# A change to a kernel

A Trainium2 kernel in raw Bass. Each change is traced through the code before it is run; then its result is given, and at the end why.

## The inputs

From the reference program:

~~~python
kernel_name = 'mk_xattn_ffn_d2_seqx_r8_8b6f01'
~~~

The reference program's inputs, by name, type and shape:

~~~text
x: float32 [4, 256, 512]
ctx_1024: float32 [4, 64, 128]
_lenS2: int32 [4]
mask_SxS2_ff0: float32 [256, 64]
L0_ffn_gate_q: int32 [1792, 512]
L0_ffn_gate_s: float32 [1792, 4]
L0_ffn_up_q: int32 [1792, 512]
L0_ffn_up_s: float32 [1792, 4]
L0_ffn_down_q: int32 [512, 1792]
L0_ffn_down_s: float32 [512, 14]
L1_xattn_L_sy: float32 [64, 64]
L1_xattn_L_gy_w: float32 [64, 128]
L1_xattn_L_gy_b: float32 [64]
L1_xattn_L_yy_w: float32 [512, 64]
L1_xattn_L_yy_b: float32 [512]
L1_xattn_L_ys: float32 [256, 512]
L1_xattn_L_ss: float32 [256, 64]
L1_xattn_L_gs_w: float32 [256, 128]
L1_xattn_L_gs_b: float32 [256]
L1_xattn_Wa_s: float32 [64, 64]
L1_xattn_Wa_h: float32 [64, 128]
L1_xattn_ba: float32 [64]
L1_xattn_conv_w: float32 [10, 1, 101]
L1_xattn_Wa_f: float32 [64, 10]
L1_xattn_va: float32 [64]
L1_ffn_gate_w: float32 [16, 512]
L1_ffn_u: float32 [896, 512]
L1_ffn_g: float32 [896, 512]
L1_ffn_d: float32 [512, 896]
~~~

## The kernel

This version passes the check below. Parts that the changes do not touch are left out, as marked.

~~~python
from contextlib import ExitStack
import numpy as np
import concourse.bass as bass
from concourse import mybir
ALU = mybir.AluOpType
ACT = mybir.ActivationFunctionType
F32 = mybir.dt.float32
F16 = mybir.dt.float16
BF16 = mybir.dt.bfloat16
I32 = mybir.dt.int32
U32 = mybir.dt.uint32
AX = mybir.AxisListType
P = 128
B, S, H = 4, 256, 512
T, D = 64, 128
NCH = 2
CL = S // NCH
KT = H // P
HEADS, HD = 32, 16
I0, IT0 = 1792, 14
NE, EI = 16, 56
I1, IT1 = NE * EI, NE * EI // P
WSCALE = 256.0
J = 64
KW = 101
FCH = 10
TH = T // 2
# ... lines 28 to 68 left out
def build(nc, a, out):
    with ExitStack() as ctx:
        def sb(name, shape, dt=F32):
            return ctx.enter_context(nc.sbuf_tensor(name, shape, dt))
# ... lines 73 to 75 left out
        xn = sb("xn", [P, 2, H])
        xT = sb("xT", [P, KT, B * CL])
# ... lines 78 to 80 left out
        vareps = sb("vareps", [P, 1])
# ... lines 82 to 89 left out
        wbig = sb("wbig", [P, 2 * KT * I0 + IT0 * H])
        sscale = sb("sscale", [P, 2, I0])
        interT = sb("interT", [P, IT0, B * CL])
        tanh_sb = sb("tanh_sb", [P, 2, 512])
        act_sb = sb("act_sb", [P, 2, 512])
# ... lines 95 to 98 left out
        ident = sb("ident", [P, P])
# ... lines 100 to 107 left out
        lsyT = sb("lsyT", [J, J])
# ... lines 109 to 125 left out
        hy = sb("hy", [P, 2, J])
# ... lines 127 to 147 left out
        ex = sb("ex", [P, 2, 8])
        rinv = sb("rinv", [P, 2, B])
# ... lines 150 to 153 left out
        sh = sb("sh", [J, B], F16)
        sl = sb("sl", [J, B], F16)
        qv = krep[:, 0, :, :].rearrange("p b t -> p (b t)").rearrange("p (i b t) -> p i b t", i=2, b=B)
        tfi = sb("tfi", [J, 8])
        xs = sb("xs", [J, 2, 12])
        ab = sb("ab", [J, 8])
# ... lines 160 to 171 stand in the diff
        shist = reuse[0:J, S * 8:S * 12].rearrange("p (l b) -> p l b", b=B)
        uT = reuse[0:J + 1, S * 12:S * 12 + B * CL].rearrange("p (b l) -> p b l", b=B)
        def in_tiles(ap, k):
            return ap.rearrange("p (k o) -> p k o", k=k)
        rin_free = rin[:].rearrange("p l b -> p (l b)").rearrange("p (g n) -> p g n", g=4)
        scores = [interT[:, 0:4, :], rin_free]
# ... lines 178 to 182 left out
        ahist2 = ahist.rearrange("p (i two) b -> p i two b", two=2)
        shist2 = shist.rearrange("p (i two) b -> p i two b", two=2)
        rin2 = rin[:].rearrange("p (i two) b -> p i two b", two=2)
        bank = [ctx.enter_context(nc.psum_tensor(f"bank{i}", [P, 512], F32)) for i in range(8)]
        nw = KT * I0
        words = wbig[:].bitcast(F16).rearrange("p (n two) -> p two n", two=2)
        wg, wu, wd = [[in_tiles(words[:, part, lo:hi], k) for part in (1, 0)]
                      for lo, hi, k in ((0, nw, KT), (nw, 2 * nw, KT), (2 * nw, 2 * nw + IT0 * H, IT0))]
# ... lines 191 to 202 stand in the diff
            product_ready high_ready low_ready low_odd xl_ready act_ready ih_ready gu_done th_done inter_done down_done x_added
            rec_done rin_ready
            vbd_zero setup_v setup_mm setup_ps setup_cp setup_a mask_ready scale_ready
# ... lines 206 to 212 stand in the diff
        x_in = [sem(f"s_x{i}") for i in range(2)]
        block = ctx.enter_context(nc.Block())
        SETUP = 25
        DPART = [(0, 3), (3, 6), (6, 9), (9, 12), (12, 14)]
        LAST = 8 + len(DPART) - 1
        STEPS = 10
        def weight_slice(n):
            if n < 8:
                lo, size = n * I0, I0
            else:
                i0, i1 = DPART[n - 8]
                lo, size = 2 * nw + i0 * H, (i1 - i0) * H
# ... lines 225 to 235 left out
        def chunk_steps(c, tile_steps):
            tiles = [tile_steps(c * B + b) for b in range(B)]
            for b in range(B):
                for j in range(STEPS):
                    if c == 0 and b > 0 and j < STEPS // 2:
                        continue
                    next(tiles[b])
                    yield
                    if c == 0 and b + 1 < B and j >= STEPS // 2:
                        next(tiles[b + 1])
                        yield
        @block.sync
        def _(sp):
# ... lines 249 to 283 left out
            for h in range(2):
                small_loads.append((ba2[h * J:(h + 1) * J, :], a["ba"]))
                small_loads.append((va2[h * J:(h + 1) * J, :], a["va"]))
                small_loads.append((wasT[:, h * J:(h + 1) * J], a["WasT"]))
                small_loads.append((lens2[h:h + 1, :], a["lens"].rearrange("b o -> o b")))
            assert len(small_loads) == SETUP
            for dst, src in small_loads:
                sp.dma_start(dst, src).then_inc(s["setup_in"], 16)
# ... lines 292 to 304 stand in the diff
        def _(pool):
            nc.gpsimd.memset(vbd[:], 0.0).then_inc(s["pchain"], 1)
            nc.gpsimd.memset(onesb[:], 1.0)
# ... lines 308 to 312 left out
            def rstd_of(n):
                pool.wait_ge(s["mv_ready"], n + 1)
                nc.gpsimd.tensor_scalar(vareps[:], mv[:, n % 2, 1:2], EPS, None, ALU.add).then_inc(s["vareps_ready"], 1)
                pool.wait_ge(s["vareps_ready"], n + 1)
                nc.gpsimd.tensor_tensor(rstd[:, n % 2, :], vareps[:], minus_half[:], ALU.pow).then_inc(s["rstd_ready"], 1)
            pool.wait_ge(s["attn_in"], 16 * 12)
            def low_part(n):
                product, _, high, low = weight_slice(n)
# ... lines 321 to 330 left out
            def attention(k):
# ... lines 332 to 340 left out
                for g in range(4):
# ... lines 342 to 344 left out
                    yield
                yield
            rstd_of(0)
            for _ in chunk_steps(0, attention):
                pass
# ... lines 350 to 357 stand in the diff
                            next(other, None)
# ... lines 359 to 365 stand in the diff
            nc.gpsimd.tensor_scalar(lssT[:, 0:J], lssT[:, 0:J], 0.5, None, ALU.mult)
            nc.gpsimd.tensor_scalar(lssT[:, 2 * J:4 * J], lssT[:, 2 * J:4 * J], 0.5, None, ALU.mult)
            nc.gpsimd.tensor_scalar(lsyT[:], lsyT[:], 0.5, None, ALU.mult)
            nc.gpsimd.tensor_scalar(wasT[:], wasT[:], 0.5, None, ALU.mult)
            nc.gpsimd.tensor_scalar(lgsT[:, J:2 * J], lgsT[:, J:2 * J], 2.0, None, ALU.mult).then_inc(s["scale_ready"], 1)
            nc.gpsimd.memset(xs[:], 0.0)
            nc.gpsimd.memset(s2[:], 0.0).then_inc(s["s_ready"], 1)
# ... lines 373 to 377 left out
            nc.gpsimd.memset(uT[J:J + 1, :, :], 1.0).then_inc(s["pchain"], 1)
            pool.wait_ge(s["pchain"], 4)
            nc.gpsimd.tensor_copy(vah[0:J, 0, :], va2[0:J, 0:1].broadcast_to([J, TH]))
            nc.gpsimd.tensor_copy(vae[0:J, 0, :], va2[0:J, 0:1].broadcast_to([J, B])).then_inc(s["pchain"], 1)
            pool.wait_ge(s["pchain"], 5)
            nc.gpsimd.tensor_copy(vah[J:P, 1, :], va2[J:P, 0:1].broadcast_to([J, TH]))
# ... lines 384 to 401 stand in the diff
        def _(dve):
            chain = [0]
            def link(ins):
                chain[0] += 1
                ins.then_inc(s["chain"], 1)
                dve.wait_ge(s["chain"], chain[0])
            def layernorm(n, k):
                if n >= 2:
                    dve.wait_ge(s["tr_done"], n - 1)
                q = n % 2
                link(nc.vector.bn_stats(stats[:, q, :], x_sb[:, k, :]))
                nc.vector.bn_aggr(mv[:, q, :], stats[:, q, :]).then_inc(s["mv_ready"], 1)
                dve.wait_ge(s["rstd_ready"], n + 1)
                nc.vector.tensor_scalar(xn[:, q, :], x_sb[:, k, :], mv[:, q, 0:1], rstd[:, q, 0:1],
                                        ALU.subtract, ALU.mult).then_inc(s["ln_ready"], 1)
            def dequantise(n):
                product, integers, _, _ = weight_slice(n)
# ... lines 419 to 421 left out
            def low_part(n):
                product, _, high, low = weight_slice(n)
# ... lines 424 to 429 left out
            def attention(k):
# ... lines 431 to 462 left out
                nc.vector.tensor_tensor(x_sb[:, k, :], x_sb[:, k, :], otmp, ALU.add).then_inc(s["attn_done"], 1)
                dve.wait_ge(s["attn_done"], k + 1)
                yield
            def swiglu(base, tiles, expert_weights, other=None):
                for it in range(tiles):
                    n = base + it
                    if other is not None:
                        for _ in range(3):
                            next(other, None)
                    dve.wait_ge(s["th_done"], n + 1)
                    q = n % 2
# ... lines 474 to 485 stand in the diff
                added[0] += 1
                nc.vector.scalar_tensor_tensor(x_sb[:, k, :], bk[:], scale, x_sb[:, k, :], ALU.mult, ALU.add).then_inc(s["x_added"], 1)
                dve.wait_ge(s["x_added"], added[0])
            dve.wait_ge(x_in[0], 16)
            layernorm(0, 0)
# ... lines 491 to 545 left out
            with dve.Fori(0, S // 2) as i:
                for par in range(2):
# ... lines 548 to 566 left out
                    nc.vector.tensor_tensor(by_half(ahn[:]), by_half(bank[7][:, 0:8]), norm, ALU.mult).then_inc(s["ahn_ready"], 1)
                    dve.wait_ge(s["prod_ready"], l + 1)
                    nc.vector.tensor_tensor(gat[:], g1[:], rs[:], ALU.add).then_inc(s["g_ready"], 1)
                    dve.wait_ge(s["ahn_ready"], l + 1)
                    spread(0).then_inc(s["q0_ready"], 1)
                    dve.wait_ge(s["kept"], l + 1)
                    spread(1).then_inc(s["q1_ready"], 1)
                    dve.wait_ge(s["tg_ready"], l + 1)
                    nc.vector.scalar_tensor_tensor(ab[:], tfi[:], 1.0, xs[:, par, 0:8], ALU.add, ALU.mult).then_inc(s["ab_ready"], 1)
                    dve.wait_ge(s["ab_ready"], l + 1)
                    nc.vector.scalar_tensor_tensor(xs[:, 1 - par, 0:4], ab[:, 0:4], 0.5, ab[:, 4:8], ALU.mult, ALU.add).then_inc(s["c_ready"], 1)
                    dve.wait_ge(s["tc_ready"], l + 1)
                    nc.vector.scalar_tensor_tensor(s2[:, 1 - par, :], xs[:, par, 8:12], 1.0, tc_sb[:], ALU.add, ALU.mult).then_inc(s["s_ready"], 1)
# ... lines 580 to 620 stand in the diff
                nc.scalar.activation(high, product, ACT.Copy).then_inc(s["high_ready"], 1)
            def attention(k):
                c, b = divmod(k, B)
                n = ln_of(k)
                act.wait_ge(s["tr_done"], n + 1)
                if b > 0:
                    act.wait_ge(s["score_done"], KT * k)
                nc.scalar.activation(xT_tile[c],
                                     attention_bank(k, 0, n)[:].rearrange("p (k t) -> p k t", k=KT), ACT.Copy).then_inc(s["xT_ready"], 1)
                yield
                sc = scores_of(k)
                for kt in range(KT):
                    act.wait_ge(s["sub_done"], k * KT + kt + 1)
                    nc.scalar.activation(sc[:, kt, :], sc[:, kt, :], ACT.Exp).then_inc(s["exp_done"], 1)
                    yield
                for g in range(4):
# ... lines 637 to 640 left out
                    nc.scalar.activation(pT[c][:, n % 2, :], attention_bank(k, 2, n)[:], ACT.Copy).then_inc(s["pt_copied"], 1)
                    for n in slices_at(k, g):
                        high_part(n)
                    yield
                yield
            def hidden_high(n, it):
# ... lines 647 to 653 stand in the diff
                        for _ in range(3):
# ... lines 655 to 667 stand in the diff
            def gates_input(c, b):
                k = c * B + b
                n = 4 * B + k
                act.wait_ge(s["tr_done"], n + 1)
                if k >= 2:
                    act.wait_ge(s["rec_done"], k - 1)
                nc.scalar.activation(xT_rec[k % 2], bank[n % 2][:].rearrange("p (k t) -> p k t", k=KT), ACT.Copy).then_inc(s["xT_ready"], 1)
                yield
                act.wait_ge(s["rec_done"], k + 1)
                for gp in range(2):
                    last = nc.scalar.activation(rin[:, c * CL:(c + 1) * CL, gp * B + b:gp * B + b + 1],
                                                bank[(6 if c == 0 else 2) + b % 2][:, gp * CL:(gp + 1) * CL].unsqueeze(2), ACT.Identity,
                                                bias=gbias[:, gp:gp + 1], scale=gscale[:, gp:gp + 1])
                last.then_inc(s["rin_ready"], 1)
                yield
            def between():
                for b in range(B):
                    yield from gates_input(0, b)
                act.wait_ge(s["setup_mm"], 1)
                act.wait_ge(s["setup_in"], 16 * SETUP)
                nc.scalar.activation(u_sb[:], bank[7][0:KW, 0:J], ACT.Copy)
                nc.scalar.activation(enc[:], bank[7][:, J:J + P], ACT.Identity, bias=ba2[:, 0:1])
                nc.scalar.activation(hy[:], bank[7][:, J + P:J + 2 * P].rearrange("p (h g) -> p h g", h=2), ACT.Copy)
                nc.scalar.activation(hg[:], bank[6][:].rearrange("p (h g) -> p h g", h=2), ACT.Copy).then_inc(s["setup_cp"], 1)
                yield
                act.wait_ge(s["setup_mm"], 2)
                nc.scalar.activation(uh[:], bank[6][:, 0:256].rearrange("p (h g) -> p h g", h=2), ACT.Copy).then_inc(s["setup_cp"], 1)
                yield
# ... lines 696 to 701 left out
            for gp in range(2):
                last = nc.scalar.activation(gbias[:, gp:gp + 1], gbias[:, gp:gp + 1], ACT.Copy, scale=gscale[:, gp:gp + 1])
# ... lines 704 to 709 left out
            with act.Fori(0, S // 2) as i:
                for par in range(2):
                    l = i * 2 + par
                    act.wait_ge(s["pre_done"], l + 1)
                    nc.scalar.activation(th_hi, bank[par][:, 0:P], ACT.Tanh).then_inc(s["th_s"], 1)
                    nc.scalar.activation(th, bank[par][:, 0:P], ACT.Tanh).then_inc(s["th_full"], 1)
                    act.wait_ge(s["et_done"], l + 1)
                    act.wait_ge(s["mx_ready"], l + 1)
                    nc.scalar.activation(eh[:], bank[3][:, 0:8], ACT.Exp, bias=nmx[:, 0:1]).then_inc(s["eh_ready"], 1)
                    nc.scalar.activation(ex[:, par, :], bank[3][:, 0:8], ACT.Exp, bias=nmx[:, 0:1]).then_inc(s["ex_ready"], 1)
                    act.wait_ge(s["g_ready"], l + 1)
                    nc.scalar.activation(xs[:, par, 4:12], gat[J:P, :], ACT.Tanh, scale=0.5)
                    nc.scalar.activation(tfi[:], gat[0:J, :], ACT.Tanh, scale=0.5).then_inc(s["tg_ready"], 1)
# ... lines 723 to 746 stand in the diff
            def transposes(n):
                pe.wait_ge(s["ln_ready"], n + 1)
                if n >= 2:
                    pe.wait_ge(s["xT_ready"], n - 1)
                for kt in range(KT):
                    last = nc.tensor.transpose(bank[n % 2][:, kt * P:(kt + 1) * P], xn[:, n % 2, kt * P:(kt + 1) * P], ident[:])
                last.then_inc(s["tr_done"], 1)
            def attention(k):
                c, b = divmod(k, B)
                n_ln = ln_of(k)
                pe.wait_ge(s["ln_ready"], n_ln + 1)
                if n_ln >= 2:
                    pe.wait_ge(s["xT_ready"], n_ln - 1)
                for kt in range(KT):
                    last = nc.tensor.transpose(attention_bank(k, 0, n_ln)[:, kt * P:(kt + 1) * P], xn[:, n_ln % 2, kt * P:(kt + 1) * P], ident[:])
# ... lines 762 to 773 left out
                for g in range(5):
                    if g < 4:
# ... lines 776 to 781 left out
                        for j in range(4):
                            last = nc.tensor.transpose(attention_bank(k, 2, n)[:, j * P:(j + 1) * P], sc[:, g, j * P:(j + 1) * P], ident[:])
                        last.then_inc(s["pt_done"], 1)
                    if g >= 1:
# ... lines 786 to 789 left out
                        for j in range(4):
                            p = 4 * (g - 1) + j
                            last = mm(bank[6 + p // 8][:, (p % 8) * 34:(p % 8) * 34 + 34], pT[c][:, n % 2, j * P:(j + 1) * P],
# ... lines 793 to 823 stand in the diff
                transposes(n)
            def gates_input(c, b):
                k = c * B + b
                transposes(4 * B + k)
                yield
                pe.wait_ge(s["xT_ready"], 4 * B + k + 1)
                if c == 0 and b == 0:
                    pe.wait_ge(s["rec_in"], 48)
                    pe.wait_ge(s["x_added"], B)
                if b >= 2:
                    pe.wait_ge(s["rin_ready"], k - 1)
                for gp in range(2):
                    for kt in range(KT):
                        last = mm(bank[(6 if c == 0 else 2) + b % 2][:, gp * CL:(gp + 1) * CL], lys[:, kt, gp * P:(gp + 1) * P],
# ... lines 838 to 840 left out
            def between():
                for b in range(B):
                    yield from gates_input(0, b)
                pe.wait_ge(s["setup_in"], 16 * SETUP)
                pe.wait_ge(s["scale_ready"], 1)
                pe.wait_ge(s["rin_ready"], B)
                mm(bank[7][0:KW, 0:J], convw[:], wafT[:], start=True, stop=True)
                for h in range(2):
                    mm(bank[7][h * J:(h + 1) * J, J:J + P], wahT[:], ctxT[:, h, :], start=True, stop=True)
                    mm(bank[7][:, J + P + h * J:J + P + (h + 1) * J], ctxT[:, h, :], lgyT[:], start=True, stop=True)
                    last = mm(bank[6][:, h * 256:(h + 1) * 256], ctxT[:, h, :], lgsT[:], start=True, stop=True)
                last.then_inc(s["setup_mm"], 1)
                yield
                pe.wait_ge(s["setup_cp"], 1)
                for hi in range(2):
                    for ho in range(2):
# ... lines 857 to 883 stand in the diff
                input_transposes(B + b, b)
# ... lines 885 to 906 stand in the diff
            pe.wait_ge(s["part_ready"], 4)
            pe.wait_ge(s["hist_done"], 4)
            def masks():
                mm(bank[2][:, 0:T], bsel[:], maskb[:], start=True, stop=False, skip_group_check=True)
                mm(bank[3][:, 0:8], etl[:], etr[:], start=True, stop=False, skip_group_check=True)
# ... lines 912 to 916 left out
            with pe.Fori(0, S // 2) as i:
                for par in range(2):
# ... lines 919 to 923 left out
                    for gp in range(2):
                        for j, st in ((0, sh), (1, sh), (2, sh), (0, sl), (1, sl)):
                            last = mm(bank[6][:, 4 * gp:4 * gp + 4], lss3[:, j, gp * P:(gp + 1) * P], st[:],
# ... lines 927 to 941 left out
                    def gates(parts, e, first, final):
                        for gp in range(2):
                            for j in parts:
                                for h in range(2):
                                    ins = mm(bank[4][:, 4 * gp:4 * gp + 4], hg3[:, j, h, gp * P:(gp + 1) * P], e[:, 4 * h:4 * h + 4],
# ... lines 947 to 952 left out
                    for h in range(2):
                        last = mm(bank[5][:, 8:12], onesb[:], el[:, 4 * h:4 * h + 4], start=False, stop=True, skip_group_check=True)
                    last.then_inc(s["sum_done"], 1)
# ... lines 956 to 958 left out
                    mm(bank[7][:, 0:8], fwd[:, 0, :], el[:], start=False, stop=True).then_inc(s["ah_done"], 1)
                    masks()
                    context_part(1 - par)
                    for h in range(2):
                        pe.wait_ge(s[f"q{h}_ready"], l + 1)
                        mm(bank[1 - par][:, 0:P], uh[:, h, :], qv[:, h, :, :], start=False, stop=False, skip_group_check=True)
            pe.wait_ge(s["hist_done"], S + 4)
# ... lines 966 to 1000 stand in the diff
    i = {k: np.asarray(v) for k, v in inputs.items()}
    ctx = i["ctx_1024"]
    perm = np.concatenate([np.arange(q * J, (q + 1) * J) for q in (1, 2, 0, 3)])
# ... lines 1004 to 1028 left out
~~~

## The check

Each version is built for the chip and then run in the instruction-level simulator with its race detector on. The run must end, and the outputs must be finite and agree with the reference within bounds. A version can fail by a data race, a semaphore race, a deadlock, NaN or inf, wrong values, a read of memory that it has not written, or a refusal by the build. The simulator fills memory that was never written with NaN and refuses most reads of bytes that still belong to an earlier tile. The race detector takes semaphore waits and drains, with what follows from them, as order. Queue order serves between TensorE's matmuls and transposes, except in the row-tile case below; on another engine it does not order a compute instruction's write after an earlier compute instruction's read, whatever the distance. It also counts as data races, when nothing orders them, two engines on one PSUM bank and 32-partition quadrant, reads included; two matmuls from different row tiles of one tiling mode into one bank and quadrant; and two Pool instructions in which different Q7 cores both read or both write the same 16 partitions, the cores being counted from each operand's start partition. A wait on an engine's compute instruction covers its earlier compute instructions. Most reads of SBUF or PSUM bytes last written under another tensor's name are refused, padding included.

## Change 1, to the kernel above

~~~diff
--- before.py
+++ after.py
@@ -160,12 +160,6 @@
         tc_sb = sb("tc_sb", [J, B])
         s2 = sb("s2", [J, 2, B])
         gwT = sb("gwT", [P, KT, NE])
-        probs = sb("probs", [P, 2, NE])
-        top8 = sb("top8", [P, 2, 8])
-        idx8 = sb("idx8", [P, 2, 8], U32)
-        idxf = sb("idxf", [P, 2, 2])
-        small = sb("small", [P, 2, 4])
-        wsel = sb("wsel", [P, 2, 2, NE])
         iota = sb("iota", [P, NE])
         reuse = sscale[:].rearrange("p a b -> p (a b)")
         ahist = reuse[:, 0:S * 8].rearrange("p (l b) -> p l b", b=8)
@@ -191,12 +185,37 @@
         x_part = [in_tiles(xT[:].rearrange("p k t -> p (k t)").bitcast(F16)[:, i * KT * B * CL:(i + 1) * KT * B * CL], KT) for i in range(2)]
         i_part = [in_tiles(interT[:].rearrange("p k t -> p (k t)").bitcast(F16)[:, i * IT0 * B * CL:(i + 1) * IT0 * B * CL], IT0) for i in range(2)]
         m1 = KT * I1
-        w1g = wbig[:, 0:m1].rearrange("p (k o) -> p k o", k=KT)
-        w1u = wbig[:, m1:2 * m1].rearrange("p (k o) -> p k o", k=KT)
-        w1d = wbig[:, 2 * m1:2 * m1 + IT1 * H].rearrange("p (k o) -> p k o", k=IT1)
-        lyy = wbig[0:J + 1, 3 * m1 + I1:3 * m1 + I1 + H]
-        expert = wbig[0:NE, 3 * m1:3 * m1 + I1]
-        wT = wbig[0:NE, 3 * m1 + I1 + H:3 * m1 + I1 + H + B * CL]
+        w1_places = ((0, m1, KT), (m1, 2 * m1, KT), (2 * m1, 3 * m1, IT1))
+        w1_float = [in_tiles(wbig[:, lo:hi], k) for lo, hi, k in w1_places]
+        w1g, w1u, w1d = [[in_tiles(words[:, part, lo:hi], k) for part in (1, 0)] for lo, hi, k in w1_places]
+        place = [3 * m1]
+        def behind(n, rows=P):
+            place[0] += n
+            return wbig[0:rows, place[0] - n:place[0]]
+        expert = behind(I1, NE)
+        lyy = behind(H, J + 1)
+        wT = [behind(B * CL, NE) for c in range(NCH)]
+        x1_part = []
+        for c in range(NCH):
+            both = behind(KT * B * CL).bitcast(F16)
+            x1_part.append([in_tiles(both[:, i * KT * B * CL:(i + 1) * KT * B * CL], KT) for i in range(2)])
+        lg = behind(B * NE).rearrange("p (b e) -> p b e", b=B)
+        probs = behind(B * NE).rearrange("p (b e) -> p b e", b=B)
+        top8 = behind(B * 8).rearrange("p (b e) -> p b e", b=B)
+        idx8 = behind(B * 8).bitcast(U32).rearrange("p (b e) -> p b e", b=B)
+        idxf = behind(B * 2).rearrange("p (b e) -> p b e", b=B)
+        lmax = behind(B).unsqueeze(2)
+        tsum = behind(B).unsqueeze(2)
+        trec = behind(B).unsqueeze(2)
+        wsel = behind(2 * B * NE).rearrange("p (j b e) -> p j b e", j=2, b=B)
+        SPLIT0 = 16
+        PIECE = 3 * m1 // (S // 2 - SPLIT0)
+        assert PIECE * (S // 2 - SPLIT0) == 3 * m1
+        piece_scaled = behind(PIECE)
+        wscale = behind(1)
+        piece_float = wbig[:, 0:3 * m1].rearrange("p (i n) -> p i n", n=PIECE)
+        piece_part = [words[:, part, 0:3 * m1].rearrange("p (i n) -> p i n", n=PIECE) for part in (1, 0)]
+        assert place[0] <= 2 * nw + IT0 * H
         names = """vareps_ready mv_ready rstd_ready x_in attn_in w0_in sc_in rec_in setup_in w1_in fin_in out_done
             gdeq_in ln_ready tr_done xT_ready chain pchain achain
             kbd_ready score_done score_read sub_done exp_done pt_done pt_copied av_part attn_done
@@ -206,7 +225,7 @@
             pre_done th_s th_full th_lo_ready eb_done et_done mx_ready eh_ready ex_ready el_ready sum_done ah_done hg_done rinv_ready ahn_ready
             prod_ready g_ready q0_ready q1_ready kept tg_ready ab_ready c_ready tc_ready s_ready sh_ready sl_ready sp_done
             hist_done part_ready
-            y_done u_ready yy_done lg_done lgx_ready pe_exp wsel_ready wt_done wT_ready""".split()
+            split_scaled split_high split_done y_done u_ready yy_done lg_done lgx_ready pe_exp wsel_ready wt_done wT_ready""".split()
         s = {n: sem("s_" + n) for n in names}
         w_sc = [sem(f"s_scl{i}") for i in range(4)]
         w_in = [sem(f"s_w{i}") for i in range(9)]
@@ -292,13 +311,13 @@
             for dst, src in ((bgy[:], a["bgy"]), (gwT[:], a["gwT"].rearrange("(k p) e -> p k e", p=P)), (iota[:], a["c_iota"])):
                 sp.dma_start(dst, src).then_inc(s["fin_in"], 16)
             sp.wait_ge(s["down_done"], 2 * B)
-            for dst, src in ((w1g, a["g1T"]), (w1u, a["u1T"]), (w1d, a["d1T"])):
+            for dst, src in zip(w1_float, (a["g1T"], a["u1T"], a["d1T"])):
                 sp.dma_start(dst, src.rearrange("(k p) o -> p k o", p=P)).then_inc(s["w1_in"], 16)
             for dst, src in ((expert, a["c_expert"]), (lyy[0:J, :], a["LyyT"]), (lyy[J:J + 1, :], a["byy"])):
                 sp.dma_start(dst, src).then_inc(s["w1_in"], 16)
             for k in range(NCH * B):
                 c, b = divmod(k, B)
-                sp.wait_ge(s["x_added"], 2 * B + 2 * B * c + B + b + 1)
+                sp.wait_ge(s["x_added"], 4 * B + k + 1)
                 sp.dma_start(out[b, c * CL:(c + 1) * CL, :], x_sb[:, k, :]).then_inc(s["out_done"], 16)
             sp.wait_ge(s["out_done"], 16 * NCH * B)
         @block.gpsimd
@@ -350,8 +369,8 @@
             for j in range(B, 2 * B):
                 rstd_of(j)
             low_part(LAST)
-            def hidden_low(base, other=None):
-                for it in range(IT0):
+            def hidden_low(base, tiles, other=None):
+                for it in range(tiles):
                     n = base + it
                     if other is not None:
                         for _ in range(6 if it == 0 else 3):
@@ -359,7 +378,7 @@
                     pool.wait_ge(s["ih_ready"], n + 1)
                     nc.gpsimd.tensor_tensor(i_part[1][:, it, :], act_sb[:, n % 2, :], i_part[0][:, it, :], ALU.subtract).then_inc(s["inter_done"], 1)
             rstd_of(2 * B)
-            hidden_low(0, chunk_steps(1, attention))
+            hidden_low(0, IT0, chunk_steps(1, attention))
             for j in range(3 * B, 5 * B):
                 rstd_of(j)
             pool.wait_ge(s["setup_in"], 16 * SETUP)
@@ -384,18 +403,52 @@
             nc.gpsimd.tensor_copy(vae[J:P, 1, :], va2[J:P, 0:1].broadcast_to([J, B])).then_inc(s["setup_v"], 1)
             pool.wait_ge(s["setup_v"], 1)
             nc.gpsimd.tensor_copy(identb[:], ident[:]).then_inc(s["hist_done"], 4)
-            hidden_low(IT0)
+            hidden_low(IT0, IT0)
             for j in range(5 * B, 6 * B):
                 rstd_of(j)
-            with pool.Fori(0, S // 2) as i:
+            def keep(i, par):
+                l = i * 2 + par
+                pool.wait_ge(s["s_ready"], l + 1)
+                nc.gpsimd.tensor_copy(shist2[:, bass.ds(i, 1), par, :], s2[:, par:par + 1, :]).then_inc(s["kept"], 1)
+                pool.wait_ge(s["rinv_ready"], l + 1)
+                nc.gpsimd.tensor_tensor(ahist2[:, bass.ds(i, 1), par, :].rearrange("p one (o b) -> p (one o) b", o=2),
+                                        ex[:, par, :].rearrange("p (o b) -> p o b", o=2),
+                                        rinv[:, par:par + 1, :].broadcast_to([P, 2, B]), ALU.mult).then_inc(s["hist_done"], 1)
+            with pool.Fori(0, SPLIT0) as i:
                 for par in range(2):
-                    l = i * 2 + par
-                    pool.wait_ge(s["s_ready"], l + 1)
-                    nc.gpsimd.tensor_copy(shist2[:, bass.ds(i, 1), par, :], s2[:, par:par + 1, :]).then_inc(s["kept"], 1)
-                    pool.wait_ge(s["rinv_ready"], l + 1)
-                    nc.gpsimd.tensor_tensor(ahist2[:, bass.ds(i, 1), par, :].rearrange("p one (o b) -> p (one o) b", o=2),
-                                            ex[:, par, :].rearrange("p (o b) -> p o b", o=2),
-                                            rinv[:, par:par + 1, :].broadcast_to([P, 2, B]), ALU.mult).then_inc(s["hist_done"], 1)
+                    keep(i, par)
+            pool.wait_ge(s["w1_in"], 96)
+            nc.gpsimd.memset(wscale, WSCALE).then_inc(s["split_scaled"], 1)
+            nc.gpsimd.memset(piece_scaled, 0.0).then_inc(s["split_done"], 1)
+            pool.wait_ge(s["split_scaled"], 1)
+            with pool.Fori(SPLIT0, S // 2) as i:
+                keep(i, 0)
+                piece = i - SPLIT0
+                pool.wait_ge(s["split_done"], piece + 1)
+                nc.gpsimd.tensor_tensor(piece_scaled.unsqueeze(1), piece_float[:, bass.ds(piece, 1), :],
+                                        wscale.unsqueeze(2).broadcast_to([P, 1, PIECE]), ALU.mult).then_inc(s["split_scaled"], 1)
+                pool.wait_ge(s["split_scaled"], piece + 2)
+                nc.gpsimd.tensor_copy(piece_part[0][:, bass.ds(piece, 1), :], piece_scaled.unsqueeze(1)).then_inc(s["split_high"], 1)
+                keep(i, 1)
+                pool.wait_ge(s["split_high"], piece + 1)
+                nc.gpsimd.tensor_tensor(piece_part[1][:, bass.ds(piece, 1), :], piece_scaled.unsqueeze(1),
+                                        piece_part[0][:, bass.ds(piece, 1), :], ALU.subtract).then_inc(s["split_done"], 1)
+            def prelude(c):
+                yield
+                for b in range(B):
+                    rstd_of(6 * B + c * B + b)
+                    yield
+                for b in range(B):
+                    cols = slice(b * CL, (b + 1) * CL)
+                    pool.wait_ge(s["xT_ready"], 6 * B + c * B + b + 1)
+                    nc.gpsimd.tensor_tensor(x1_part[c][1][:, :, cols], xT[:, :, cols], x1_part[c][0][:, :, cols], ALU.subtract).then_inc(s["xl_ready"], 1)
+                    yield
+                yield
+                yield
+            for _ in prelude(0):
+                pass
+            hidden_low(2 * IT0, IT1, prelude(1))
+            hidden_low(2 * IT0 + IT1, IT1)
             for n in range(6 * B, 8 * B):
                 rstd_of(n)
         @block.vector
@@ -474,12 +527,12 @@
                     if n >= 2:
                         dve.wait_ge(s["inter_done"], n - 1)
                     link(nc.vector.scalar_tensor_tensor(act_sb[:, q, :], tanh_sb[:, q, :], 1.0, bank[2 + q][:], ALU.add, ALU.mult))
+                    scaled = nc.vector.scalar_tensor_tensor(act_sb[:, q, :], act_sb[:, q, :], 0.5 / WSCALE ** 2, bank[4 + q][:], ALU.mult, ALU.mult)
                     if expert_weights:
-                        link(nc.vector.scalar_tensor_tensor(act_sb[:, q, :], act_sb[:, q, :], 0.5, bank[4 + q][:], ALU.mult, ALU.mult))
-                        nc.vector.tensor_tensor(interT[:, it, :], act_sb[:, q, :], bank[q][:], ALU.mult).then_inc(s["inter_done"], 1)
+                        link(scaled)
+                        nc.vector.tensor_tensor(act_sb[:, q, :], act_sb[:, q, :], bank[q][:], ALU.mult).then_inc(s["act_ready"], 1)
                     else:
-                        nc.vector.scalar_tensor_tensor(act_sb[:, q, :], act_sb[:, q, :], 0.5 / WSCALE ** 2, bank[4 + q][:],
-                                                       ALU.mult, ALU.mult).then_inc(s["act_ready"], 1)
+                        scaled.then_inc(s["act_ready"], 1)
             added = [0]
             def add_residual(k, bk, ready, count, scale=1.0):
                 dve.wait_ge(ready, count)
@@ -580,41 +633,54 @@
                     nc.vector.scalar_tensor_tensor(sh[:], xs[:, par, 8:12], 1.0, tc_sb[:], ALU.add, ALU.mult).then_inc(s["sh_ready"], 1)
                     dve.wait_ge(s["sh_ready"], l + 1)
                     nc.vector.tensor_tensor(sl[:], s2[:, 1 - par, :], sh[:], ALU.subtract).then_inc(s["sl_ready"], 1)
+            def prelude(c):
+                yield
+                for b in range(B):
+                    k = c * B + b
+                    add_residual(k, bank[6 + (b + 1) % 2], s["yy_done"], k + 1)
+                    layernorm(6 * B + k, k)
+                    yield
+                for b in range(B):
+                    yield
+                dve.wait_ge(s["lg_done"], c + 1)
+                logits = bank[7][:, 0:B * NE].rearrange("p (b e) -> p b e", b=B)
+                link(nc.vector.tensor_reduce(lmax, logits, AX.X, ALU.max))
+                nc.vector.tensor_tensor(lg, logits, lmax.broadcast_to([P, B, NE]), ALU.subtract).then_inc(s["lgx_ready"], 1)
+                dve.wait_ge(s["pe_exp"], c + 1)
+                for b in range(B):
+                    ins = nc.vector.max(top8[:, b, :], probs[:, b, :])
+                link(ins)
+                nc.vector.tensor_tensor(tsum, top8[:, :, 0:1], top8[:, :, 1:2], ALU.add)
+                for b in range(B):
+                    ins = nc.vector.max_index(idx8[:, b, :], top8[:, b, :], probs[:, b, :])
+                link(ins)
+                nc.vector.reciprocal(trec, tsum)
+                link(nc.vector.tensor_copy(idxf, idx8[:, :, 0:2]))
+                nc.vector.tensor_tensor(top8[:, :, 0:2], top8[:, :, 0:2], trec.broadcast_to([P, B, 2]), ALU.mult)
+                if c > 0:
+                    dve.wait_ge(s["wt_done"], c)
+                for j in range(2):
+                    ins = nc.vector.tensor_tensor(wsel[:, j], iota[:].unsqueeze(1).broadcast_to([P, B, NE]),
+                                                  idxf[:, :, j:j + 1].broadcast_to([P, B, NE]), ALU.is_equal)
+                link(ins)
+                for j in range(2):
+                    ins = nc.vector.tensor_tensor(wsel[:, j], wsel[:, j], top8[:, :, j:j + 1].broadcast_to([P, B, NE]), ALU.mult)
+                link(ins)
+                nc.vector.tensor_tensor(wsel[:, 0], wsel[:, 0], wsel[:, 1], ALU.add).then_inc(s["wsel_ready"], 1)
+                yield
+                yield
+            for _ in prelude(0):
+                pass
             for c in range(NCH):
+                swiglu(2 * IT0 + c * IT1, IT1, True, prelude(1) if c == 0 else None)
                 for b in range(B):
                     k = c * B + b
-                    add_residual(k, bank[6 + b % 2], s["yy_done"], k + 1)
-                    layernorm(24 + k, k)
-                for b in range(B):
-                    k = c * B + b
-                    q = k % 2
-                    dve.wait_ge(s["lg_done"], k + 1)
-                    link(nc.vector.tensor_reduce(small[:, q, 0:1], bank[2 + q][:, 0:NE], AX.X, ALU.max, negate=True))
-                    nc.vector.tensor_copy(small[:, q, 1:2], small[:, q, 0:1]).then_inc(s["lgx_ready"], 1)
-                    dve.wait_ge(s["pe_exp"], k + 1)
-                    link(nc.vector.max(top8[:, q, :], probs[:, q, :]))
-                    nc.vector.tensor_scalar(small[:, q, 2:3], top8[:, q, 0:1], top8[:, q, 1:2], None, ALU.add)
-                    link(nc.vector.max_index(idx8[:, q, :], top8[:, q, :], probs[:, q, :]))
-                    link(nc.vector.reciprocal(small[:, q, 3:4], small[:, q, 2:3]))
-                    link(nc.vector.tensor_copy(idxf[:, q, :], idx8[:, q, 0:2]))
-                    link(nc.vector.tensor_scalar(top8[:, q, 0:2], top8[:, q, 0:2], small[:, q, 3:4], None, ALU.mult))
-                    for j in range(2):
-                        ins = nc.vector.tensor_scalar(wsel[:, q, j, :], iota[:], idxf[:, q, j:j + 1], top8[:, q, j:j + 1], ALU.is_equal, ALU.mult)
-                    link(ins)
-                    if k >= 2:
-                        dve.wait_ge(s["wt_done"], k - 1)
-                    link(nc.vector.tensor_tensor(wsel[:, q, 0, :], wsel[:, q, 0, :], wsel[:, q, 1, :], ALU.add))
-                    nc.vector.tensor_copy(small[:, q, 2:3], small[:, q, 3:4]).then_inc(s["wsel_ready"], 1)
-                swiglu(2 * IT0 + c * IT1, IT1, True)
-                for b in range(B):
-                    k = c * B + b
-                    add_residual(k, bank[6 + b % 2], s["down_done"], 2 * B + k + 1)
+                    add_residual(k, bank[6 + b % 2], s["down_done"], 2 * B + k + 1, 1 / WSCALE)
         @block.scalar
         def _(act):
             def copy_xT(n, b):
                 act.wait_ge(s["tr_done"], n + 1)
-                dst = x_part[0] if n // B in (1, 3) else xT
-                nc.scalar.activation(dst[:, :, b * CL:(b + 1) * CL], bank[n % 2][:].rearrange("p (k t) -> p k t", k=KT), ACT.Copy).then_inc(s["xT_ready"], 1)
+                nc.scalar.activation(x_part[0][:, :, b * CL:(b + 1) * CL], bank[n % 2][:].rearrange("p (k t) -> p k t", k=KT), ACT.Copy).then_inc(s["xT_ready"], 1)
             def high_part(n):
                 product, _, high, _ = weight_slice(n)
                 act.wait_ge(s["product_ready"], n + 1)
@@ -647,7 +713,6 @@
                 act.wait_ge(s["act_ready"], n + 1)
                 nc.scalar.activation(i_part[0][:, it, :], act_sb[:, n % 2, :], ACT.Copy).then_inc(s["ih_ready"], 1)
             def tanh_gate(base, tiles, other=None):
-                first = tiles == IT0
                 for it in range(tiles):
                     n = base + it
                     if other is not None:
@@ -655,13 +720,11 @@
                             next(other, None)
                     act.wait_ge(s["gu_done"], n + 1)
                     if n >= 2:
-                        act.wait_ge(s["act_ready"] if n < 2 * IT0 else s["inter_done"], n - 1)
-                    nc.scalar.activation(tanh_sb[:, n % 2, :], bank[2 + n % 2][:], ACT.Tanh,
-                                         scale=0.5 / WSCALE if first else 0.5).then_inc(s["th_done"], 1)
-                    if first and it > 0:
+                        act.wait_ge(s["act_ready"], n - 1)
+                    nc.scalar.activation(tanh_sb[:, n % 2, :], bank[2 + n % 2][:], ACT.Tanh, scale=0.5 / WSCALE).then_inc(s["th_done"], 1)
+                    if it > 0:
                         hidden_high(n - 1, it - 1)
-                if first:
-                    hidden_high(base + tiles - 1, tiles - 1)
+                hidden_high(base + tiles - 1, tiles - 1)
             for _ in chunk_steps(0, attention):
                 pass
             high_part(LAST)
@@ -723,24 +786,33 @@
                     act.wait_ge(s["c_ready"], l + 1)
                     nc.scalar.activation(tc_sb[:], xs[:, 1 - par, 0:4], ACT.Tanh, scale=0.5).then_inc(s["tc_ready"], 1)
             act.wait_ge(s["fin_in"], 48)
-            for c in range(NCH):
+            def prelude(c):
                 act.wait_ge(s["y_done"], c + 1)
                 if c > 0:
                     act.wait_ge(s["yy_done"], B * c)
-                nc.scalar.activation(uT[0:J, :, :], bank[4][0:J, :].rearrange("p (l b) -> p b l", b=B),
+                nc.scalar.activation(uT[0:J, :, :], bank[6][0:J, :].rearrange("p (l b) -> p b l", b=B),
                                      ACT.Tanh, bias=bgy[:, 0:1]).then_inc(s["u_ready"], 1)
-                for b in range(B):
-                    if c > 0 and b == 0:
-                        act.wait_ge(s["gu_done"], 2 * IT0 + c * IT1)
-                    copy_xT(24 + B * c + b, b)
-                for b in range(B):
-                    k = c * B + b
-                    q = k % 2
-                    act.wait_ge(s["lgx_ready"], k + 1)
-                    nc.scalar.activation(probs[:, q, :], bank[2 + q][:, 0:NE], ACT.Exp, bias=small[:, q, 1:2]).then_inc(s["pe_exp"], 1)
-                    act.wait_ge(s["wt_done"], k + 1)
-                    nc.scalar.activation(wT[:, b * CL:(b + 1) * CL], bank[4 + q][0:NE, 0:CL], ACT.Copy).then_inc(s["wT_ready"], 1)
-                tanh_gate(2 * IT0 + c * IT1, IT1)
+                yield
+                for b in range(B):
+                    yield
+                if c > 0:
+                    act.wait_ge(s["lg_done"], c)
+                for b in range(B):
+                    act.wait_ge(s["tr_done"], 6 * B + c * B + b + 1)
+                    for dst in (xT, x1_part[c][0]):
+                        last = nc.scalar.activation(dst[:, :, b * CL:(b + 1) * CL], bank[6 + (b + 1) % 2][:].rearrange("p (k t) -> p k t", k=KT), ACT.Copy)
+                    last.then_inc(s["xT_ready"], 1)
+                    yield
+                act.wait_ge(s["lgx_ready"], c + 1)
+                nc.scalar.activation(probs, lg, ACT.Exp).then_inc(s["pe_exp"], 1)
+                yield
+                act.wait_ge(s["wt_done"], c + 1)
+                nc.scalar.activation(wT[c], bank[6][0:NE, :], ACT.Copy).then_inc(s["wT_ready"], 1)
+                yield
+            for _ in prelude(0):
+                pass
+            for c in range(NCH):
+                tanh_gate(2 * IT0 + c * IT1, IT1, prelude(1) if c == 0 else None)
         @block.tensor
         def _(pe):
             mm = nc.tensor.matmul
@@ -793,31 +865,34 @@
                                       vbd[:, b, p // 2, :], start=True, stop=True)
                         last.then_inc(s["av_part"], 1)
                     yield
-            def first_gate_up(base, other=None):
-                for it in range(IT0):
+            def gate_up(base, tiles, g, u, x, weights=None, other=None):
+                for it in range(tiles):
                     n = base + it
                     if n >= 2:
                         pe.wait_ge(s["act_ready"], n - 1)
-                    for w, bk in ((wg, bank[2 + n % 2]), (wu, bank[4 + n % 2])):
+                    if weights is not None:
+                        mm(bank[n % 2][:], expert[:, it * P:(it + 1) * P], weights, start=True, stop=True)
+                    for w, bk in ((g, bank[2 + n % 2]), (u, bank[4 + n % 2])):
                         for kt in range(KT):
                             for wi, xi in ((0, 0), (1, 0), (0, 1)):
-                                last = mm(bk[:], w[wi][:, kt, it * P:(it + 1) * P], x_part[xi][:, kt, :],
+                                last = mm(bk[:], w[wi][:, kt, it * P:(it + 1) * P], x[xi][:, kt, :],
                                           start=(kt == 0 and wi + xi == 0), stop=(kt == KT - 1 and xi == 1))
-                            if other is not None and (w is wg and kt in (0, 3) or w is wu and kt == 1):
+                            if other is not None and (w is g and kt in (0, 3) or w is u and kt == 1):
                                 next(other, None)
                     last.then_inc(s["gu_done"], 1)
-            def first_down(c, after):
+            def down(inter, tiles, w, added, after=None):
                 for b in range(B):
                     if b == 0:
-                        pe.wait_ge(s["inter_done"], (c + 1) * IT0)
-                    if b >= 2:
-                        pe.wait_ge(s["x_added"], c * B + b - 1)
-                    for it in range(IT0):
+                        pe.wait_ge(s["inter_done"], inter)
+                    if added > 0 or b >= 2:
+                        pe.wait_ge(s["x_added"], added + b - 1)
+                    for it in range(tiles):
                         for ii, wi in ((0, 0), (0, 1), (1, 0)):
-                            last = mm(bank[6 + b % 2][:], i_part[ii][:, it, b * CL:(b + 1) * CL], wd[wi][:, it, :],
-                                      start=(it == 0 and ii + wi == 0), stop=(it == IT0 - 1 and ii == 1))
+                            last = mm(bank[6 + b % 2][:], i_part[ii][:, it, b * CL:(b + 1) * CL], w[wi][:, it, :],
+                                      start=(it == 0 and ii + wi == 0), stop=(it == tiles - 1 and ii == 1))
                     last.then_inc(s["down_done"], 1)
-                    after(b)
+                    if after is not None:
+                        after(b)
             def input_transposes(n, b):
                 if b >= 2:
                     pe.wait_ge(s["xl_ready"], B * (n // B // 2) + b - 1)
@@ -857,27 +932,6 @@
                         last = mm(bank[6][:, hi * P + ho * J:hi * P + ho * J + J], ker[:, hi - ho + 1, :], u_sb[:], start=True, stop=True)
                 last.then_inc(s["setup_mm"], 1)
                 yield
-            def gate_up(base, tiles, g, u, weights):
-                for it in range(tiles):
-                    n = base + it
-                    if n >= 2:
-                        pe.wait_ge(s["inter_done"], n - 1)
-                    if weights:
-                        mm(bank[n % 2][:], expert[:, it * P:(it + 1) * P], wT[:], start=True, stop=True)
-                    for w, bk in ((g, bank[2 + n % 2]), (u, bank[4 + n % 2])):
-                        for kt in range(KT):
-                            last = mm(bk[:], w[:, kt, it * P:(it + 1) * P], xT[:, kt, :], start=(kt == 0), stop=(kt == KT - 1))
-                    last.then_inc(s["gu_done"], 1)
-            def down(base_inter, tiles, w, base_add):
-                for b in range(B):
-                    if b == 0:
-                        pe.wait_ge(s["inter_done"], base_inter + tiles)
-                    if b >= 2:
-                        pe.wait_ge(s["x_added"], base_add + b - 1)
-                    for it in range(tiles):
-                        last = mm(bank[6 + b % 2][:], interT[:, it, b * CL:(b + 1) * CL], w[:, it, :], start=(it == 0), stop=(it == tiles - 1))
-                    last.then_inc(s["down_done"], 1)
-            pe.wait_ge(s["attn_in"], 16 * 12)
             for _ in chunk_steps(0, attention):
                 pass
             for b in range(B):
@@ -885,22 +939,22 @@
             pe.wait_ge(s["low_ready"], 4)
             pe.wait_ge(s["low_odd"], 4)
             pe.wait_ge(s["xl_ready"], B)
-            first_gate_up(0, chunk_steps(1, attention))
+            gate_up(0, IT0, wg, wu, x_part, other=chunk_steps(1, attention))
             pe.wait_ge(s["low_ready"], 7)
             pe.wait_ge(s["low_odd"], 6)
             def next_input(b):
                 if b < 2:
                     for j in (2 * b, 2 * b + 1):
                         input_transposes(3 * B + j, j)
-            first_down(0, next_input)
+            down(IT0, IT0, wd, 0, next_input)
             pe.wait_ge(s["xl_ready"], 2 * B)
-            first_gate_up(IT0, between())
+            gate_up(IT0, IT0, wg, wu, x_part, other=between())
             pe.wait_ge(s["setup_cp"], 2)
             def last_gates(b):
                 for j in ([b - 1] if b >= 1 else []) + ([b] if b == B - 1 else []):
                     for _ in gates_input(1, j):
                         pass
-            first_down(1, last_gates)
+            down(2 * IT0, IT0, wd, B, last_gates)
             pe.wait_ge(s["setup_v"], 1)
             pe.wait_ge(s["mask_ready"], 1)
             pe.wait_ge(s["rin_ready"], 2 * B)
@@ -966,35 +1020,50 @@
             pe.wait_ge(s["kept"], S)
             pe.wait_ge(s["fin_in"], 48)
             pe.wait_ge(s["w1_in"], 96)
+            def prelude(c):
+                for h in range(2):
+                    mm(bank[6][0:J, :], hy[:, h, :], ahist[:, c * CL:(c + 1) * CL, 4 * h:4 * h + 4], start=(h == 0), stop=False)
+                mm(bank[6][0:J, :], lsyT[:], shist[:, c * CL:(c + 1) * CL, :], start=False, stop=True).then_inc(s["y_done"], 1)
+                yield
+                pe.wait_ge(s["u_ready"], c + 1)
+                before = (2 + c) * B
+                for b in range(B):
+                    if b >= 2:
+                        pe.wait_ge(s["x_added"], before + b - 1)
+                    mm(bank[6 + (b + 1) % 2][:], uT[:, b, :], lyy, start=True, stop=True).then_inc(s["yy_done"], 1)
+                    yield
+                for b in range(B):
+                    n = 6 * B + c * B + b
+                    pe.wait_ge(s["ln_ready"], n + 1)
+                    if b < 2:
+                        pe.wait_ge(s["x_added"], before + 3 + b)
+                    else:
+                        pe.wait_ge(s["xT_ready"], n - 1)
+                    for kt in range(KT):
+                        last = nc.tensor.transpose(bank[6 + (b + 1) % 2][:, kt * P:(kt + 1) * P], xn[:, n % 2, kt * P:(kt + 1) * P], ident[:])
+                    last.then_inc(s["tr_done"], 1)
+                    yield
+                pe.wait_ge(s["xT_ready"], 6 * B + (c + 1) * B)
+                for b in range(B):
+                    for kt in range(KT):
+                        last = mm(bank[7][:, b * NE:(b + 1) * NE], xT[:, kt, b * CL:(b + 1) * CL], gwT[:, kt, :], start=(kt == 0), stop=(kt == KT - 1))
+                last.then_inc(s["lg_done"], 1)
+                yield
+                pe.wait_ge(s["wsel_ready"], c + 1)
+                for b in range(B):
+                    last = nc.tensor.transpose(bank[6][0:NE, b * CL:(b + 1) * CL], wsel[:, 0, b, :], ident[:])
+                last.then_inc(s["wt_done"], 1)
+                yield
+            for _ in prelude(0):
+                pass
+            pe.wait_ge(s["split_done"], S // 2 - SPLIT0 + 1)
             for c in range(NCH):
-                for h in range(2):
-                    mm(bank[4][0:J, :], hy[:, h, :], ahist[:, c * CL:(c + 1) * CL, 4 * h:4 * h + 4], start=(h == 0), stop=False)
-                mm(bank[4][0:J, :], lsyT[:], shist[:, c * CL:(c + 1) * CL, :], start=False, stop=True).then_inc(s["y_done"], 1)
-                pe.wait_ge(s["u_ready"], c + 1)
-                for b in range(B):
-                    k = c * B + b
-                    pe.wait_ge(s["x_added"], 2 * B + 2 * B * c + max(b - 1, 0))
-                    mm(bank[6 + b % 2][:], uT[:, b, :], lyy[:], start=True, stop=True).then_inc(s["yy_done"], 1)
-                for b in range(B):
-                    transposes(24 + c * B + b)
-                pe.wait_ge(s["xT_ready"], 24 + c * B + B)
-                for b in range(B + 1):
-                    k = c * B + b
-                    if b < B:
-                        if k >= 2:
-                            pe.wait_ge(s["pe_exp"], k - 1)
-                        for kt in range(KT):
-                            last = mm(bank[2 + k % 2][:, 0:NE], xT[:, kt, b * CL:(b + 1) * CL], gwT[:, kt, :], start=(kt == 0), stop=(kt == KT - 1))
-                        last.then_inc(s["lg_done"], 1)
-                    if b >= 1:
-                        k -= 1
-                        pe.wait_ge(s["wsel_ready"], k + 1)
-                        if k >= 2:
-                            pe.wait_ge(s["wT_ready"], k - 1)
-                        nc.tensor.transpose(bank[4 + k % 2][0:NE, 0:P], wsel[:, k % 2, 0, :], ident[:]).then_inc(s["wt_done"], 1)
-                pe.wait_ge(s["wT_ready"], c * B + B)
-                gate_up(2 * IT0 + c * IT1, IT1, w1g, w1u, True)
-                down(2 * IT0 + c * IT1, IT1, w1d, 2 * B + 2 * B * c + B)
+                pe.wait_ge(s["wT_ready"], c + 1)
+                pe.wait_ge(s["xl_ready"], (3 + c) * B)
+                gate_up(2 * IT0 + c * IT1, IT1, w1g, w1u, x1_part[c], wT[c], prelude(1) if c == 0 else None)
+                if c == 0:
+                    pe.wait_ge(s["wT_ready"], 2)
+                down(2 * IT0 + (c + 1) * IT1, IT1, w1d, (4 + c) * B)
 def kernel(**inputs):
     import concourse.bacc as bacc
     from concourse.bass_utils import run_bass_kernel_spmd
~~~

### Trace

**Step 1. Hunks in order.**
- Tensors probs, top8, idx8, idxf, small, wsel go as separate allocations.
- The wbig views are redrawn: w1_float, fp16 pairs w1g/w1u/w1d, then `behind()` slices.
- Semaphores split_scaled, split_high, split_done are added.
- SP: w1 loads and output waits on x_added.
- Pool: hidden_low takes `tiles`, the history loop is cut in two with an in-place split of the weights, prelude is added. Context `for n in range(6 * B, 8 * B)` stands after it.
- DVE: swiglu's expert path, batched routing in prelude, residual scale.
- ACT: copy_xT, tanh_gate, prelude.
- PE: gate_up and down merged, one attn_in wait removed, prelude on banks 6 and 7.

**Step 2. Layout.** m1 = 4*896 = 3584, so 3*m1 = 10752 and PIECE = 10752/112 = 96, exact. Places: expert to 11648, lyy 12160, wT 13184, x1_part 17280, lg 17344, probs 17408, top8 17440, idx8 17472, idxf 17480, three small ones 17492, wsel 17620, piece_scaled 17716, wscale 17717. The bound is 14336 + 7168 = 21504, so the assert holds. w1d is 7*512 = 3584 wide, as its place is.

**Step 3. Who may still read wbig when it is rewritten?** SP waits `down_done, 2 * B` before six loads, 6*16 = 96. Pool waits `w1_in, 96` before the memsets of wscale and piece_scaled, so the old wd readers are finished.

**Step 4. Split loop.** Memsets give split_scaled 1 and split_done 1. Piece 0 waits split_done 1, multiplies (split_scaled 2), waits 2, copies high (split_high 1), waits 1, subtracts (split_done 2). Piece 50 waits 51, then 52, then 51. Piece 111 leaves split_done at 113, and PE waits `S // 2 - SPLIT0 + 1` = 113. The high copy overwrites float words only after piece_scaled is complete. Broadcast shapes are all [P, 1, 96]. Every operand starts at partition 0, so Q7 cores match.

**Step 5. Does removing PE's attn_in wait expose ident?** PE's first printed act in attention is the wait on ln_ready. DVE reaches that increment after `rstd_ready`, which Pool raises in rstd_of(0), after its own `attn_in, 16 * 12`. The order follows through three waits.

**Step 6. Bank 6 and 7 in prelude(0).** The y matmul writes bank 6 after the recurrence. PE has waited q1_ready 256, which follows the gat add on DVE, whose operands come from the gate banks, and the ahn read of bank 7. The lines producing rs are left out. Then yy goes 7, 6, 7, 6: b=2 waits x_added 9, b=3 waits 10. Transposes b=0 and 1 wait 11 and 12; b=2 and 3 wait xT_ready 25 and 26. Logits enter bank 7 after xT_ready 28, weights' transposes enter bank 6 after wsel_ready. Each reader of the previous contents is covered.

**Step 7. Can prelude(1) hang inside the expert tiles?** Every engine has 11 yields; PE, ACT and DVE make 21 nexts, Pool 6 + 6*3 = 24. Tile 0: PE issues y, yy0, yy1; ACT's tanh needs y_done 2 and yy_done 4. Tile 1: DVE's LN 30 waits tr_done 29, PE's sixth next, which needs x_added 15, raised by the add just ahead of that LN. LN 31 waits tr_done 30, PE's seventh next in tile 2, whose entry needs act_ready 29 from DVE tile 0. Tile 3: lg needs xT_ready 32 from ACT's tile 2, then lgx, pe_exp, wsel, wt, wT. No cycle is found.

**Step 8. xT reuse for c=1.** ACT overwrites xT after lg_done 1 and tr_done 29. Pool's read of xT for c=0 raised xl_ready 12, which PE awaited before those transposes. Ordered. i_part for c=1 is written after gu_done 36, behind down(0) on PE.

**Step 9. Counts.** x_added: 8 from the first FFN, 12 and 16 from the two yy rounds, then 17 to 24. Output k waits 17+k. Down waits 15..18 and 19..22. Scales: tanh 0.5/256, act 0.5/256², residual 1/256. All agree.

**Step 10. DVE routing chain.** max is linked, max_index is linked, reciprocal reads tsum behind that link, top8's scaling follows the linked idxf copy, and the link on is_equal covers it. Only one PSUM operand appears per instruction. Clean.

**Step 11. How often does Pool now run rstd_of(24..31)?** prelude(0) runs `rstd_of(6 * B + c * B + b)` for 24..27, prelude(1) for 28..31. After both hidden_low calls the unchanged context remains:
`for n in range(6 * B, 8 * B):` / `rstd_of(n)`.
The hunk header says 18 old lines and 52 new; counting gives exactly these with the loop as context, so it really survives. Each n is executed a second time.

At that point mv_ready, vareps_ready and rstd_ready are each 32. n=24: the wait mv_ready 25 passes at once; tensor_scalar writes vareps, raising vareps_ready to 33. `pool.wait_ge(s["vareps_ready"], n + 1)` asks for 25 and passes on old increments, so the pow that reads vareps is not held for the write. n=25: the wait for mv_ready 26 passes at once, and tensor_scalar writes vareps again while pow(24) may still be reading it. Formerly mv_ready n+1 came only after DVE had consumed an earlier rstd; now nothing stands between. n=31 is alike. No wait blocks, so this is no hang, and its rstd values are read by nobody.

**Step 12. Does queue order rescue it?** The check states that on an engine other than TensorE queue order does not put a write after an earlier read. The Trainium skill's GPSIMD Engine Reference says that completion does not hold back the next Pool instruction, and gives a hazard for a different core's partitions; here the cores match, but the detector's rule still applies. The vareps write of n=25 against the read of n=24 is unordered on every schedule.

**Step 13. Weighing.** Layout, split, interleaving, banks and scales close. The leftover loop double-runs rstd_of with stale thresholds, giving unordered accesses to vareps at the tail of the Pool stream. Values should be right, since the results are unused. The forecast is a data race.

Verdict before the run: it fails with a data race (chance of passing: 4 in 100).

### Result

The version failed with a data race.

~~~text
RaceCondition: Single-core race (core 0)
READ(vareps) without proper synchronization with prior op WRITE(vareps) which is Pool instruction #1031, but this READ is only synchronized with Pool instructions through #1028.
Prior Instruction I-618 :  PL TensorScalarPtr wait:S[s_mv_ready]>=25 out=[dt.float32@vareps_set:[[1, 128], [1, 1]]] in=[dt.float32@mv_set+1:[[4, 128], [1, 1]], 0.00001] op0=AluOpType.add reverse0=False op1=AluOpType.bypass reverse1=False apply_transpose=False is_tensor_scalar_addr=False is_scalar_tensor_tensor=False is_tensor_tensor_scan=False negate_second_output=False  update:S[s_vareps_ready]++1
Current Instruction I-620 :  PL TensorTensor wait:S[s_vareps_ready]>=25 out=[dt.float32@rstd_set:[[2, 128], [1, 1]]] in=[dt.float32@vareps_set:[[1, 128], [1, 1]], dt.float32@minus_half_set:[[1, 128], [1, 1]]] op=AluOpType.pow  update:S[s_rstd_ready]++1
~~~

## Trying a fix

Step 11 found it. The WRITE I-618, waiting `s_mv_ready` at 25, is the repeated `rstd_of(24)`; the READ I-620 waits `s_vareps_ready` at 25, long passed, so it is synchronized only through Pool #1028, not #1031. The leftover loop must go; `prelude` already supplies 24 to 31.

~~~diff
--- before.py
+++ after.py
@@ -450,6 +450,4 @@
             hidden_low(2 * IT0, IT1, prelude(1))
             hidden_low(2 * IT0 + IT1, IT1)
-            for n in range(6 * B, 8 * B):
-                rstd_of(n)
         @block.vector
         def _(dve):
~~~

Without the loop, each of 0 to 31 should run `rstd_of` once, and the two thresholds for 24 to 31 count only their own increments. No wait needs `rstd_ready` above 32, so nothing starves. The reported read came after the split loop and both `hidden_low` calls on Pool, which makes a hidden race there unlikely. What remains is the last `down`, the residuals and the numerical bounds of the split weights. A pass is likely. Chance of passing: 88 in 100.

The patched version passed the check.

The pass confirms that the repeated calls were the fault; the patched version was not run on a chip. The patch cures it and gives up nothing the change set out to do. The forecast is wrong that the thresholds "count only their own increments": `n + 1` counts all earlier ones too, and needs the new one only while each n runs once. That 1 to 3 and 9 to 11 run once rests on left-out lines.

## Why change 1 failed

The deciding rule, from the message and the check, is that, off TensorE, a read after a write on the same engine needs an order that semaphore waits or a drain give, and a wait that older increments already meet gives none for this write.

The same loop stood in the passing kernel. There each n ran once, so exactly 24 increments preceded n=24, and the `pow` needed the new write's increment to start.

On a chip no output would change. After `hidden_low(2 * IT0 + IT1, IT1)` no printed line reads the recomputed `rstd`; the last layernorm is finished by then, and no wait depends on the extra counts. Not run.

The trace in hindsight. Step 11 decided it: it found the surviving loop and named the pair of the message. Step 12 then leaned on another pair, the n=25 write against the n=24 read; the thresholds make that one unordered too, but the message names the read after write. The patched version has neither. Step 6 rested partly on left-out lines, as it said itself. The patched version's pass, with only the two lines deleted, settles the open questions on the weight split, the interleaving of `prelude(1)`, the bank 6 and 7 order and the removed `attn_in` wait, for the simulator only.

To carry over. When work moves into a new generator or helper, check that the old call site is gone. A helper that waits on absolute counts such as `n + 1` loses the order that those waits gave if the same n runs twice, because old increments meet the wait.
